# Single-pass adaLN differential-attention kernel with hand-placed semaphores: projection and epilogue work interleaved with the attention loop over five engines

A Trainium2 kernel in raw Bass, reviewed for correctness before it was run.

## The reference

~~~python
import numpy as np
import jax
import jax.numpy as jnp
def _softmax(x, axis=-1):
    return jax.nn.softmax(x, axis=axis)
def _gelu(x):
    return jax.nn.gelu(x, approximate=True)
def _silu(x):
    return jax.nn.silu(x)
def _sigmoid(x):
    return jax.nn.sigmoid(x)
def _layernorm(x, axis=-1, eps=1e-05):
    m = jnp.mean(x, axis=axis, keepdims=True)
    v = jnp.var(x, axis=axis, keepdims=True)
    return (x - m) / jnp.sqrt(v + eps)
def _scatter_add(tgt, idx, src, axis=0):
    return tgt.at[idx].add(src)
def _segment_sum(src, seg, n):
    return jax.ops.segment_sum(src, seg, n)
kernel_name = 'mk_adaln_d1_jaxref_r4_7e2388'
def setup_inputs(seed: int=0):
    np.random.seed(seed)
    _w = jnp.asarray
    def _L0_attn_setup():
        import jax, jax.numpy as jnp
        import numpy as np
        EMBED_DIM = 256
        NUM_HEADS = 16
        DEPTH = 12
        HEAD_DIM = EMBED_DIM // NUM_HEADS // 2
        LAMBDA_INIT = float(0.8 - 0.6 * np.exp(-0.3 * DEPTH))
        B, T = (2, 512)
        key = jax.random.key(seed)
        ks = jax.random.split(key, 10)
        s = 0.02
        return {'query': jax.random.normal(ks[0], (B, T, EMBED_DIM), jnp.float32), 'Wq': jax.random.normal(ks[1], (EMBED_DIM, EMBED_DIM), jnp.float32) * s, 'Wk': jax.random.normal(ks[2], (EMBED_DIM, EMBED_DIM), jnp.float32) * s, 'Wv': jax.random.normal(ks[3], (EMBED_DIM, EMBED_DIM), jnp.float32) * s, 'Wo': jax.random.normal(ks[4], (EMBED_DIM, EMBED_DIM), jnp.float32) * s, 'lambda_q1': jax.random.normal(ks[5], (HEAD_DIM,), jnp.float32) * 0.1, 'lambda_k1': jax.random.normal(ks[6], (HEAD_DIM,), jnp.float32) * 0.1, 'lambda_q2': jax.random.normal(ks[7], (HEAD_DIM,), jnp.float32) * 0.1, 'lambda_k2': jax.random.normal(ks[8], (HEAD_DIM,), jnp.float32) * 0.1, 'subln_w': jnp.ones((2 * HEAD_DIM,), jnp.float32)}
    _L0_attn_in = _L0_attn_setup()
    def _L0_ffn_setup():
        import jax, jax.numpy as jnp
        import numpy as np
        EPS = 1e-05
        @jax.custom_vjp
        def ste_quantize(w):
            scale = jnp.maximum(jnp.mean(jnp.abs(w)), EPS)
            return jnp.clip(jnp.round(w / scale), -1.0, 1.0)
        def _ste_fwd(w):
            return (ste_quantize(w), None)
        def _ste_bwd(_, g):
            return (g,)
        ste_quantize.defvjp(_ste_fwd, _ste_bwd)
        key = jax.random.key(seed)
        k1, k2 = jax.random.split(key)
        x = jax.random.normal(k1, (8, 2048, 256), dtype=jnp.float32)
        weight = jax.random.normal(k2, (256, 256), dtype=jnp.float32) * 0.02
        return {'x': x, 'weight': weight}
    _L0_ffn_in = _L0_ffn_setup()
    _L0_c = _w((lambda *s: np.random.randn(*s).astype(np.float32) * 0.05)(4, 256))
    _L0_wmod = _w((lambda *s: np.random.randn(*s).astype(np.float32) * 0.05)(256, 6 * 256) * 256 ** (-0.5))
    _d = {'L0_attn_query': _L0_attn_in['query'], 'L0_attn_Wq': _L0_attn_in['Wq'], 'L0_attn_Wk': _L0_attn_in['Wk'], 'L0_attn_Wv': _L0_attn_in['Wv'], 'L0_attn_Wo': _L0_attn_in['Wo'], 'L0_attn_lambda_q1': _L0_attn_in['lambda_q1'], 'L0_attn_lambda_k1': _L0_attn_in['lambda_k1'], 'L0_attn_lambda_q2': _L0_attn_in['lambda_q2'], 'L0_attn_lambda_k2': _L0_attn_in['lambda_k2'], 'L0_attn_subln_w': _L0_attn_in['subln_w'], 'L0_ffn_weight': _L0_ffn_in['weight'], 'L0_c': _L0_c, 'L0_wmod': _L0_wmod}
    _x0 = _d['L0_attn_query']
    _d['L0_attn_query'] = jax.random.normal(jax.random.fold_in(jax.random.key(seed), 1), (4, 2048, 256), dtype=_x0.dtype)
    del _x0
    return _d
def reference(L0_attn_query, L0_attn_Wq, L0_attn_Wk, L0_attn_Wv, L0_attn_Wo, L0_attn_lambda_q1, L0_attn_lambda_k1, L0_attn_lambda_q2, L0_attn_lambda_k2, L0_attn_subln_w, L0_ffn_weight, L0_c, L0_wmod):
    def _L0_attn_ref(query, Wq, Wk, Wv, Wo, lambda_q1, lambda_k1, lambda_q2, lambda_k2, subln_w):
        import jax, jax.numpy as jnp
        import numpy as np
        EMBED_DIM = 256
        NUM_HEADS = 16
        DEPTH = 12
        HEAD_DIM = EMBED_DIM // NUM_HEADS // 2
        LAMBDA_INIT = float(0.8 - 0.6 * np.exp(-0.3 * DEPTH))
        B, T = (2, 512)
        Bsz, Tt, E = query.shape
        H, hd = (NUM_HEADS, HEAD_DIM)
        scaling = hd ** (-0.5)
        q = jnp.einsum('bte,fe->btf', query, Wq).reshape(Bsz, Tt, 2 * H, hd).transpose(0, 2, 1, 3)
        k = jnp.einsum('bse,fe->bsf', query, Wk).reshape(Bsz, Tt, 2 * H, hd).transpose(0, 2, 1, 3)
        v = jnp.einsum('bse,fe->bsf', query, Wv).reshape(Bsz, Tt, H, 2 * hd).transpose(0, 2, 1, 3)
        q = q * scaling
        scores = jnp.einsum('bhtd,bhsd->bhts', q, k)
        attn_w = jax.nn.softmax(scores.astype(jnp.float32), axis=-1).astype(q.dtype)
        lam1 = jnp.exp(jnp.sum(lambda_q1 * lambda_k1))
        lam2 = jnp.exp(jnp.sum(lambda_q2 * lambda_k2))
        lam = lam1 - lam2 + LAMBDA_INIT
        aw = attn_w.reshape(Bsz, H, 2, Tt, Tt)
        aw = aw[:, :, 0] - lam * aw[:, :, 1]
        attn = jnp.einsum('bhts,bhsd->bhtd', aw, v)
        x32 = attn.astype(jnp.float32)
        normed = (x32 * jax.lax.rsqrt(jnp.mean(x32 * x32, axis=-1, keepdims=True) + 1e-05)).astype(attn.dtype)
        attn = normed * subln_w
        attn = attn * (1.0 - LAMBDA_INIT)
        out = attn.transpose(0, 2, 1, 3).reshape(Bsz, Tt, H * 2 * hd)
        return jnp.einsum('bte,fe->btf', out, Wo)
    def _L0_ffn_ref(x, weight):
        import jax, jax.numpy as jnp
        import numpy as np
        EPS = 1e-05
        @jax.custom_vjp
        def ste_quantize(w):
            scale = jnp.maximum(jnp.mean(jnp.abs(w)), EPS)
            return jnp.clip(jnp.round(w / scale), -1.0, 1.0)
        def _ste_fwd(w):
            return (ste_quantize(w), None)
        def _ste_bwd(_, g):
            return (g,)
        ste_quantize.defvjp(_ste_fwd, _ste_bwd)
        w_ternary = ste_quantize(weight)
        scale = jnp.maximum(jnp.mean(jnp.abs(weight)), EPS)
        return jnp.einsum('bsi,oi->bso', x, w_ternary * scale)
    x = L0_attn_query
    mod = (_silu(L0_c) @ L0_wmod).reshape(L0_c.shape[0], 6, 1, -1)
    sa, ca, ga, sb, cb, gb = (mod[:, 0], mod[:, 1], mod[:, 2], mod[:, 3], mod[:, 4], mod[:, 5])
    ga = (2 * (ga >= 0) - 1) * jnp.maximum(jnp.abs(ga), 0.25)
    gb = (2 * (gb >= 0) - 1) * jnp.maximum(jnp.abs(gb), 0.25)
    h = _layernorm(x, axis=-1) * (1 + ca) + sa
    x = x + ga * _L0_attn_ref(h, L0_attn_Wq, L0_attn_Wk, L0_attn_Wv, L0_attn_Wo, L0_attn_lambda_q1, L0_attn_lambda_k1, L0_attn_lambda_q2, L0_attn_lambda_k2, L0_attn_subln_w)
    h = _layernorm(x, axis=-1) * (1 + cb) + sb
    x = x + gb * _L0_ffn_ref(h, L0_ffn_weight)
    return x
_drawn_inputs = setup_inputs
def setup_inputs(seed=0):
    import zlib
    import numpy as np
    out = dict(_drawn_inputs(seed))
    spreads = {'L0_attn_subln_w': (1.0, 0.6)}
    factors = {'L0_attn_Wq': 4.673,
     'L0_attn_Wk': 4.588,
     'L0_attn_Wv': 4.17,
     'L0_attn_Wo': 4.221,
     'L0_attn_lambda_q1': 8.0,
     'L0_attn_lambda_k1': 8.0,
     'L0_attn_lambda_q2': 8.0,
     'L0_attn_lambda_k2': 8.0}
    for name, (base, spread) in spreads.items():
        noise = np.random.default_rng([zlib.crc32(name.encode()), seed]).standard_normal(out[name].shape)
        drawn = base * np.exp(spread * noise) if base else spread * noise
        out[name] = jnp.asarray(drawn.astype(out[name].dtype))
    for name, factor in factors.items():
        out[name] = (out[name] * factor).astype(out[name].dtype)
    return out
~~~

## The kernel

A first version; none has passed the check yet.

The kernel computes the whole adaLN block: modulation, layernorm, differential attention, output projection, second layernorm and ternary FFN. Queries and keys are split into three bf16 parts so that scores keep near-fp32 accuracy, and the row maximum is subtracted through three extra contraction rows. While batch `b` runs attention, the PE, Vector and Pool streams also carry projection steps for batch `b+1` and epilogue steps for batch `b-1`, spread over the eight segments of a body. All ordering is by explicit counting semaphores.

~~~python
from contextlib import ExitStack
import numpy as np
import concourse.bass as bass
from concourse import mybir
ALU = mybir.AluOpType
ACT = mybir.ActivationFunctionType
AX = mybir.AxisListType
F32 = mybir.dt.float32
BF16 = mybir.dt.bfloat16
P = 128
def wait_alone(eng, sem, value, passed):
    eng.wait_ge(sem, value)
    eng.sem_inc(passed, 1)
class Chain:
    def __init__(self, eng, sem, start, passed=None):
        self.eng, self.sem, self.start, self.count, self.passed = eng, sem, start, 0, passed
    def then(self, instruction):
        self.count += 1
        instruction.then_inc(self.sem, 1)
        self.eng.wait_ge(self.sem, self.start + self.count)
        if self.passed:
            self.eng.sem_inc(self.passed, 1)
def adaln_diff_attention(nc, x, wqT, wkT, wvT, woT, lq1, lk1, lq2, lk2, subln, wfT, cT, wmod, out):
    B, T, E = x.shape
    HD = lq1.shape[0]
    VD = 2 * HD
    NH = E // VD
    NS = 2 * NH
    NG = NS // 4
    CH = 512
    NC = T // CH
    NB = T // P
    BPC = CH // P
    EC = E // P
    PAIRS = 2
    SLOTS = 3
    PRING = 4
    LAG = 2
    VW = 32
    PARTS = 3
    UNITS = NC * NB
    BODY = 2 * UNITS
    SEGS = 2 * NC
    GP = NG // 2
    assert GP == NC
    QK_ROWS = [(0, 0), (0, 1), (1, 0), (1, 1), (0, 2), (2, 0)]
    KQ = HD * len(QK_ROWS)
    KS_ROWS = KQ + PARTS
    LAMBDA_INIT = float(0.8 - 0.6 * np.exp(-0.3 * 12))
    SCALING = float(np.float32(HD ** -0.5))
    EPS = 1e-5
    A_STEPS, E_STEPS = 8, 6
    S_LINKS, E_LINKS = 7, 6
    GROUP_LOADS = 2 * 2 * len(QK_ROWS) + 2 + 1
    ROW_LOADS = 2 * 2 * len(QK_ROWS)
    DMA = 16
    q_scr = nc.dram_tensor("q_scr", [B, PARTS, E, T], BF16, kind="Internal").ap()
    k_scr = nc.dram_tensor("k_scr", [B, PARTS, E, T], BF16, kind="Internal").ap()
    v_scr = nc.dram_tensor("v_scr", [B, NG, P, NB, 2 * VW], F32, kind="Internal").ap()
    m_scr = nc.dram_tensor("m_scr", [B, PARTS, NS, T], BF16, kind="Internal").ap()
    attn_scr = nc.dram_tensor("attn_scr", [B, E, T], F32, kind="Internal").ap()
    mod_scr = nc.dram_tensor("mod_scr", [B, 6, E], F32, kind="Internal").ap()
    with ExitStack() as ctx:
        def sb(name, shape, dt=F32):
            return ctx.enter_context(nc.sbuf_tensor(name, shape, dt))
        def sem(name):
            return ctx.enter_context(nc.semaphore(name))
        ident = sb("ident", [P, P])
        ones = sb("ones", [P, P])
        neg_half = sb("neg_half", [P, 16])
        wq, wk, wv, wo, wf = (sb(f"w_{n}", [P, EC, E]) for n in ("q", "k", "v", "o", "f"))
        wmod_sb = sb("wmod_sb", [P, EC, 6 * E])
        c_sb = sb("c_sb", [P, EC, B])
        c_exp = sb("c_exp", [P, EC, B])
        silu = sb("silu", [P, EC, B])
        mod_sb = sb("mod_sb", [B, 6, E])
        gate_abs = sb("gate_abs", [B, E])
        gate_sign = sb("gate_sign", [B, E])
        w_sum = sb("w_sum", [P, 1])
        w_scale = sb("w_scale", [P, 1])
        w_half = sb("w_half", [P, 2])
        w_low = sb("w_low", [P, EC, E])
        lam_in = sb("lam_in", [P, 4, HD])
        lam_prod = sb("lam_prod", [P, 2, HD])
        lam_sum = sb("lam_sum", [P, 2])
        lam_exp = sb("lam_exp", [P, 2])
        coef = sb("coef", [P, 1])
        subln_sb = sb("subln_sb", [2 * 32, VD])
        keys = [sb(f"keys{i}", [P, PAIRS, T], BF16) for i in range(2)]
        queries = [sb(f"queries{i}", [P, PAIRS, T], BF16) for i in range(2)]
        values = [sb(f"values{i}", [P, NB, 2, VW]) for i in range(2)]
        probs = sb("probs", [P, PRING, PAIRS, 2, CH])
        seg_t = sb("seg_t", [P, CH // 32, 32])
        seg_r = sb("seg_r", [P, CH // 32])
        seg_rc = sb("seg_rc", [P, CH // 32])
        seg_w = sb("seg_w", [P, CH // 32, VD])
        seg_w2 = sb("seg_w2", [64, CH // 32, VD])
        seg_d = sb("seg_d", [64, CH // 32, VD])
        seg_sq = sb("seg_sq", [64, CH // 32, VD])
        seg_ss = sb("seg_ss", [64, CH // 32])
        seg_ms = sb("seg_ms", [64, CH // 32])
        seg_rs = sb("seg_rs", [64, CH // 32])
        seg_n = sb("seg_n", [64, CH // 32, VD])
        seg_a = sb("seg_a", [32, CH // 32, 2 * VD])
        seg_o = sb("seg_o", [32, CH])
        a_x = sb("a_x", [P, BPC, E])
        a_cols = sb("a_cols", [P, 2, EC])
        stats = sb("stats", [P, BPC, 6])
        moments = sb("moments", [P, BPC, 2])
        a_ve = sb("a_ve", [P, BPC])
        a_rstd = sb("a_rstd", [P, BPC])
        normed = sb("normed", [P, BPC, E])
        a_hT = sb("a_hT", [P, EC, CH])
        a_qk = sb("a_qk", [P, 4, CH])
        a_rest = sb("a_rest", [P, CH])
        a_parts = sb("a_parts", [P, 4, PARTS, CH], BF16)
        a_v = sb("a_v", [P, NG, BPC, 2, VW])
        e_attn = sb("e_attn", [P, EC, CH])
        e_x = sb("e_x", [P, BPC, E])
        e_cols = sb("e_cols", [P, 2, EC])
        e_gate = sb("e_gate", [P, 2, E])
        e_open_t = sb("e_open_t", [P, 1])
        e_tmp = sb("e_tmp", [P, 2, E])
        e_x2 = sb("e_x2", [P, BPC, E])
        e_ve = sb("e_ve", [P, BPC])
        e_rstd = sb("e_rstd", [P, BPC])
        e_hT = sb("e_hT", [P, EC, CH])
        e_y = sb("e_y", [P, BPC, E])
        m_cols = sb("m_cols", [P, NB, NS])
        m_rows = sb("m_rows", [NS, T])
        m_parts = sb("m_parts", [NS, PARTS, T], BF16)
        ps = ctx.enter_context(nc.psum_tensor("ps", [P, 8, 512], F32))
        slots = [ps[:, 2 * s:2 * s + 2, :] for s in range(SLOTS)]
        pv = ps[:, 6, :]
        aux = ps[:, 7, :]
        sp_passed, pool_passed, pe_passed, dve_passed = (sem(f"{e}_passed") for e in ("sp", "pool", "pe", "dve"))
        consts_set = sem("consts_set")
        ident_set = sem("ident_set")
        weights_loaded = sem("weights_loaded")
        small_loaded = sem("small_loaded")
        c_exp_done = sem("c_exp_done")
        start_chain = sem("start_chain")
        silu_done = sem("silu_done")
        mod_product = sem("mod_product")
        mod_done = sem("mod_done")
        mod_stored = sem("mod_stored")
        w_sum_done = sem("w_sum_done")
        w_total = sem("w_total")
        setup_done = sem("setup_done")
        lam_sum_done = sem("lam_sum_done")
        lam_exp_done = sem("lam_exp_done")
        a_loaded = sem("a_loaded")
        a_var = sem("a_var")
        a_rstd_done = sem("a_rstd_done")
        a_normed = sem("a_normed")
        a_product = sem("a_product")
        a_evacuated = sem("a_evacuated")
        a_split = sem("a_split")
        a_pool_chain = sem("a_pool_chain")
        a_chain = sem("a_chain")
        a_stored = sem("a_stored")
        e_loaded = sem("e_loaded")
        e_open = sem("e_open")
        e_product = sem("e_product")
        e_evacuated = sem("e_evacuated")
        e_var = sem("e_var")
        e_rstd_done = sem("e_rstd_done")
        e_normed = sem("e_normed")
        e_chain = sem("e_chain")
        e_stored = sem("e_stored")
        m_open = sem("m_open")
        m_rows_loaded = sem("m_rows_loaded")
        m_scores = sem("m_scores")
        m_reduced = sem("m_reduced")
        m_transposed = sem("m_transposed")
        m_chain = sem("m_chain")
        m_done = sem("m_done")
        m_stored = sem("m_stored")
        group_loaded = [sem(f"group_loaded{i}") for i in range(2)]
        scores_ready = sem("scores_ready")
        exp_done = sem("exp_done")
        pv_done = sem("pv_done")
        pv_read = sem("pv_read")
        s_chain = sem("s_chain")
        s_chain_n = sem("s_chain_n")
        seg_ms_done = sem("seg_ms_done")
        seg_rs_done = sem("seg_rs_done")
        seg_done = sem("seg_done")
        seg_stored = sem("seg_stored")
        block = ctx.enter_context(nc.Block())
        @block.sync
        def _(sp):
            for name, w, src in (("q", wq, wqT), ("k", wk, wkT), ("v", wv, wvT), ("o", wo, woT), ("f", wf, wfT)):
                sp.dma_start(w[:, :, :], src.rearrange("(c p) f -> p c f", p=P)).then_inc(weights_loaded, DMA)
            sp.dma_start(wmod_sb[:, :, :], wmod.rearrange("(c p) f -> p c f", p=P)).then_inc(weights_loaded, DMA)
            sp.dma_start(c_sb[:, :, :], cT.rearrange("(c p) b -> p c b", p=P)).then_inc(small_loaded, DMA)
            for i, v in enumerate((lq1, lk1, lq2, lk2)):
                sp.dma_start(lam_in[:, i, :], v.rearrange("(o d) -> o d", o=1).broadcast_to([P, HD])).then_inc(small_loaded, DMA)
            sp.dma_start(subln_sb[:, :], subln.rearrange("(o d) -> o d", o=1).broadcast_to([64, VD])).then_inc(small_loaded, DMA)
            sp.wait_ge(mod_done, 1)
            sp.dma_start(mod_scr, mod_sb[:, :, :]).then_inc(mod_stored, DMA)
            sp.wait_ge(mod_stored, DMA)
            def inside(value, most, why):
                return nc.s_assert_within(value, 0, most, skip_runtime_bounds_check_because=why)
            def a_loads(b, tc):
                sp.dma_start(a_x[:, :, :], x[bass.ds(b, 1), bass.ds(tc * CH, CH), :].rearrange("o (n p) e -> p (o n) e", p=P)).then_inc(a_loaded, DMA)
                for c in range(EC):
                    sp.dma_start(a_cols[:, :, c], mod_scr[bass.ds(b, 1), 0:2, c * P:(c + 1) * P].rearrange("o k p -> p (o k)"), allow_slow_non_contiguous=True).then_inc(a_loaded, DMA)
            def a_store_qk(job, b, tc, i):
                wait_alone(sp, a_split, job * 4 + i + 1, sp_passed)
                dst = (q_scr, k_scr)[i // 2]
                c = i % 2
                sp.dma_start(dst[bass.ds(b, 1), :, c * P:(c + 1) * P, bass.ds(tc * CH, CH)].rearrange("o s p t -> p (o s) t"),
                             a_parts[:, i, :, :]).then_inc(a_stored, DMA)
            def a_store_v(job, b, tc):
                sp.wait_ge(a_evacuated, (job + 1) * A_STEPS)
                for g in range(NG):
                    sp.dma_start(v_scr[bass.ds(b, 1), g, :, bass.ds(tc * BPC, BPC), :].rearrange("o p n w -> p (o n) w"),
                                 a_v[:, g, :, :, :].rearrange("p n h w -> p n (h w)")).then_inc(a_stored, DMA)
            def a_wait(job):
                wait_alone(sp, a_stored, (job + 1) * (4 + NG) * DMA, sp_passed)
            def e_loads(b, tc):
                for c in range(EC):
                    sp.dma_start(e_attn[:, c, :], attn_scr[bass.ds(b, 1), c * P:(c + 1) * P, bass.ds(tc * CH, CH)].rearrange("o p t -> p (o t)")).then_inc(e_loaded, DMA)
                sp.dma_start(e_x[:, :, :], x[bass.ds(b, 1), bass.ds(tc * CH, CH), :].rearrange("o (n p) e -> p (o n) e", p=P)).then_inc(e_loaded, DMA)
                for c in range(EC):
                    sp.dma_start(e_cols[:, :, c], mod_scr[bass.ds(b, 1), 3:5, c * P:(c + 1) * P].rearrange("o k p -> p (o k)"), allow_slow_non_contiguous=True).then_inc(e_loaded, DMA)
                for i, kind in enumerate((2, 5)):
                    sp.dma_start(e_gate[:, i, :], mod_scr[bass.ds(b, 1), kind, :].broadcast_to([P, E])).then_inc(e_loaded, DMA)
            def e_store(job, b, tc):
                sp.wait_ge(e_evacuated, (job + 1) * E_STEPS)
                sp.dma_start(out[bass.ds(b, 1), bass.ds(tc * CH, CH), :].rearrange("o (n p) e -> p (o n) e", p=P), e_y[:, :, :]).then_inc(e_stored, DMA)
                wait_alone(sp, e_stored, (job + 1) * DMA, sp_passed)
            def rows_of(b, g, buf, loaded):
                for half in range(2):
                    for r, (qp, kp) in enumerate(QK_ROWS):
                        at = 64 * half + HD * r
                        for tile, scr, part in ((queries[buf], q_scr, qp), (keys[buf], k_scr, kp)):
                            src = scr[bass.ds(b, 1), part, bass.ds(g * 4 * HD + half * 2 * HD, 2 * HD), :]
                            sp.dma_start(tile[at:at + HD, :, :], src.rearrange("o (s d) t -> d (o s) t", d=HD)).then_inc(loaded, DMA)
            def group_loads(b, g, buf):
                rows_of(b, g, buf, group_loaded[buf])
                for half in range(2):
                    at = 64 * half + KQ
                    src = m_scr[bass.ds(b, 1), :, bass.ds(g * 4 + half * 2, 2), :]
                    sp.dma_start(queries[buf][at:at + PARTS, :, :], src.rearrange("o i s t -> (o i) s t")).then_inc(group_loaded[buf], DMA)
                src = v_scr[bass.ds(b, 1), bass.ds(g, 1), :, :, :]
                sp.dma_start(values[buf][:, :, :, :].rearrange("p n h w -> p n (h w)"),
                             src.rearrange("o u p n w -> p (o u n) w")).then_inc(group_loaded[buf], DMA)
            with sp.Fori(0, NC) as tc:
                a_loads(0, tc)
                for i in range(4):
                    a_store_qk(tc, 0, tc, i)
                a_store_v(tc, 0, tc)
                a_wait(tc)
            with sp.Fori(0, B) as b:
                with sp.Fori(0, NG) as g:
                    rows_of(b, g, 0, m_rows_loaded)
                    sp.wait_ge(m_scores, (b * NG + g + 1) * (4 * NB))
                sp.wait_ge(m_done, b + 1)
                sp.dma_start(m_scr[bass.ds(b, 1), :, :, :].rearrange("o i s t -> s (o i) t"), m_parts[:, :, :]).then_inc(m_stored, DMA)
                sp.wait_ge(m_stored, (b + 1) * DMA)
                group_loads(b, 0, 0)
                with sp.Fori(0, GP) as gp:
                    body = b * GP + gp
                    ejob = (body + (B - 1) * GP) % (B * GP)
                    group_loads(b, gp * 2 + 1, 1)
                    after, before = (b + 1) % B, (b + B - 1) % B
                    with sp.If(b < B - 1):
                        a_loads(after, gp)
                    with sp.If(b > 0):
                        e_loads(before, gp)
                    for s in range(SEGS):
                        if s in (1, 2):
                            with sp.If(b < B - 1):
                                a_store_qk(body + NC, after, gp, 2 * (s - 1))
                                a_store_qk(body + NC, after, gp, 2 * (s - 1) + 1)
                        if s == 3:
                            with sp.If(b < B - 1):
                                a_store_v(body + NC, after, gp)
                        if s == 7:
                            with sp.If(b > 0):
                                e_store(ejob, before, gp)
                            with sp.If(b < B - 1):
                                a_wait(body + NC)
                        sp.wait_ge(seg_done, body * SEGS + s + 1)
                        sp.dma_start(attn_scr[bass.ds(b, 1), bass.ds((gp * 2 + s // NC) * 32, 32), (s % NC) * CH:(s % NC + 1) * CH].rearrange("o p t -> p (o t)"),
                                     seg_o[:, :]).then_inc(seg_stored, DMA)
                        if s == NC:
                            with sp.If(gp < GP - 1):
                                sp.wait_ge(pv_done, body * BODY + UNITS)
                                group_loads(b, inside(gp * 2 + 2, NG - 1, "inside If(gp < GP - 1)"), 0)
                    sp.wait_ge(seg_stored, (body + 1) * SEGS * DMA)
            with sp.Fori(0, NC) as tc:
                e_loads(B - 1, tc)
                e_store((B - 1) * NC + tc, B - 1, tc)
        @block.gpsimd
        def _(pool):
            nc.gpsimd.memset(ones[:, :], 1.0).then_inc(consts_set, 1)
            nc.gpsimd.memset(neg_half[:, :], -0.5).then_inc(consts_set, 1)
            nc.gpsimd.memset(ident[:, :], 0.0).then_inc(ident_set, 1)
            pool.wait_ge(ident_set, 1)
            nc.gpsimd.affine_select(out=ident[:, :], in_=ident[:, :], compare_op=ALU.not_equal, fill=1.0, base=0,
                                    pattern=[[-1, P]], channel_multiplier=1).then_inc(ident_set, 1)
            for buf in range(2):
                nc.gpsimd.memset(keys[buf][:, :, :], 1.0).then_inc(consts_set, 1)
            nc.gpsimd.memset(a_v[:, :, :, :, :], 0.0).then_inc(consts_set, 1)
            pool.wait_ge(consts_set, 5)
            nc.gpsimd.memset(a_v[:, :, :, :, VD:VD + 1], 1.0).then_inc(consts_set, 1)
            def a_power(job):
                pool.wait_ge(a_var, job + 1)
                nc.gpsimd.tensor_tensor(a_rstd[:, :], a_ve[:, :], neg_half[:, 0:BPC], ALU.pow).then_inc(a_rstd_done, 1)
            def a_split_parts(job, i):
                src = a_qk[:, i, :]
                link = Chain(pool, a_pool_chain, job * 12 + i * 3, pool_passed)
                wait_alone(pool, a_evacuated, job * A_STEPS + 3 + i, pool_passed)
                link.then(nc.gpsimd.tensor_copy(a_parts[:, i, 0, :], src))
                link.then(nc.gpsimd.tensor_tensor(a_rest[:, :], src, a_parts[:, i, 0, :], ALU.subtract))
                link.then(nc.gpsimd.tensor_copy(a_parts[:, i, 1, :], a_rest[:, :]))
                nc.gpsimd.tensor_tensor(a_parts[:, i, 2, :], a_rest[:, :], a_parts[:, i, 1, :], ALU.subtract).then_inc(a_split, 1)
                wait_alone(pool, a_split, job * 4 + i + 1, pool_passed)
            def e_power(job):
                pool.wait_ge(e_var, job + 1)
                nc.gpsimd.tensor_tensor(e_rstd[:, :], e_ve[:, :], neg_half[:, 0:BPC], ALU.pow).then_inc(e_rstd_done, 1)
            with pool.Fori(0, NC) as tc:
                a_power(tc)
                for i in range(4):
                    a_split_parts(tc, i)
            with pool.Fori(0, B) as b:
                with pool.Fori(0, GP) as gp:
                    body = b * GP + gp
                    ejob = (body + (B - 1) * GP) % (B * GP)
                    with pool.If(b < B - 1):
                        a_power(body + NC)
                    for s in range(SEGS):
                        if s in (1, 2):
                            with pool.If(b < B - 1):
                                a_split_parts(body + NC, 2 * (s - 1))
                                a_split_parts(body + NC, 2 * (s - 1) + 1)
                        if s == 5:
                            with pool.If(b > 0):
                                e_power(ejob)
                        pool.wait_ge(seg_ms_done, body * SEGS + s + 1)
                        nc.gpsimd.tensor_tensor(seg_rs[:, :], seg_ms[:, :], neg_half[0:64, :], ALU.pow).then_inc(seg_rs_done, 1)
            with pool.Fori(0, NC) as tc:
                e_power((B - 1) * NC + tc)
        @block.scalar
        def _(act):
            act.wait_ge(small_loaded, 6 * DMA)
            nc.scalar.activation(c_exp[:, :, :], c_sb[:, :, :], ACT.Exp, scale=-1.0).then_inc(c_exp_done, 1)
            act.wait_ge(lam_sum_done, 1)
            nc.scalar.activation(lam_exp[:, :], lam_sum[:, :], ACT.Exp).then_inc(lam_exp_done, 1)
            with act.Fori(0, B * GP) as body:
                for n in range(2 * BODY):
                    u = n // PAIRS
                    act.wait_ge(scores_ready, body * (2 * BODY) + n + 1)
                    if n % PAIRS == 0 and u >= PRING:
                        act.wait_ge(pv_done, body * BODY + u - PRING + 1)
                    nc.scalar.activation(probs[:, u % PRING, n % PAIRS, :, :], slots[n % SLOTS], ACT.Exp).then_inc(exp_done, 1)
        @block.tensor
        def _(pe):
            pe.wait_ge(weights_loaded, 6 * DMA)
            pe.wait_ge(silu_done, 1)
            for k in range(3):
                for c in range(EC):
                    last = nc.tensor.matmul(ps[0:B, k, :], silu[:, c, :], wmod_sb[:, c, k * 512:(k + 1) * 512], start=(c == 0), stop=(c == EC - 1))
            last.then_inc(mod_product, 1)
            pe.wait_ge(w_sum_done, 1)
            pe.wait_ge(consts_set, 6)
            nc.tensor.matmul(ps[:, 3, 0:1], ones[:, :], w_sum[:, :], start=True, stop=True).then_inc(w_total, 1)
            pe.wait_ge(ident_set, 2)
            pe.wait_ge(setup_done, 1)
            def transposes(src, c):
                for n in range(BPC):
                    last = nc.tensor.transpose(aux[:, n * P:(n + 1) * P], src[:, n, c * P:(c + 1) * P], ident[:, :])
                return last
            def token_products(hT, w, n0):
                for n in range(n0, n0 + 2):
                    for c in range(EC):
                        last = nc.tensor.matmul(aux[:, (n - n0) * E:(n - n0 + 1) * E], hT[:, c, n * P:(n + 1) * P], w[:, c, :],
                                                start=(c == 0), stop=(c == EC - 1))
                return last
            def a_step(job, i):
                if i == 0:
                    pe.wait_ge(a_normed, job + 1)
                else:
                    pe.wait_ge(a_evacuated, job * A_STEPS + i)
                if i < 2:
                    last = transposes(normed, i)
                elif i < 6:
                    w = (wq, wk)[(i - 2) // 2]
                    f = (i - 2) % 2
                    for c in range(EC):
                        last = nc.tensor.matmul(aux, w[:, c, f * P:(f + 1) * P], a_hT[:, c, :], start=(c == 0), stop=(c == EC - 1))
                else:
                    last = token_products(a_hT, wv, (i - 6) * 2)
                last.then_inc(a_product, 1)
            def e_step(job, i):
                if i == 0:
                    pe.wait_ge(e_loaded, (job + 1) * 7 * DMA)
                    pe.wait_ge(e_open, job + 1)
                else:
                    pe.wait_ge(e_evacuated, job * E_STEPS + i)
                if i < 2:
                    last = token_products(e_attn, wo, i * 2)
                elif i < 4:
                    pe.wait_ge(e_normed, job + 1)
                    last = transposes(normed, i - 2)
                else:
                    last = token_products(e_hT, wf, (i - 4) * 2)
                last.then_inc(e_product, 1)
            def scores(body, u, n):
                buf, tc, blk = u // UNITS, u // NB % NC, u % NB
                if n >= SLOTS:
                    pe.wait_ge(exp_done, body * (2 * BODY) + n - SLOTS + 1)
                for half in range(2):
                    at = 64 * half
                    last = nc.tensor.matmul(slots[n % SLOTS][:, half, :], keys[buf][at:at + KS_ROWS, n % PAIRS, blk * P:(blk + 1) * P],
                                            queries[buf][at:at + KS_ROWS, n % PAIRS, tc * CH:(tc + 1) * CH], start=True, stop=True)
                last.then_inc(scores_ready, 1)
            def weighted(body, u):
                buf, blk, seg = u // UNITS, u % NB, u // NB
                if blk == 0:
                    pe.wait_ge(pv_read, body * SEGS + seg + 1)
                pe.wait_ge(exp_done, body * (2 * BODY) + PAIRS * (u + 1))
                for pair in range(PAIRS):
                    for half in range(2):
                        j = 32 * (2 * pair + half)
                        last = nc.tensor.matmul(pv[j:j + VW, :], values[buf][:, blk, half, :], probs[:, u % PRING, pair, half, :],
                                                start=(blk == 0), stop=(blk == NB - 1))
                last.then_inc(pv_done, 1)
            with pe.Fori(0, NC) as tc:
                for i in range(A_STEPS):
                    a_step(tc, i)
            with pe.Fori(0, B) as b:
                wait_alone(pe, m_open, b + 1, pe_passed)
                with pe.Fori(0, NG) as g:
                    pe.wait_ge(m_rows_loaded, (b * NG + g + 1) * (ROW_LOADS * DMA))
                    for n in range(4 * NB):
                        head, blk = n // NB, n % NB
                        pair, at = head // 2, 64 * (head % 2)
                        pe.wait_ge(m_reduced, (b * NG + g) * (4 * NB) + n + 1)
                        for k in range(NC):
                            last = nc.tensor.matmul(ps[:, 4 * (n % 2) + k, :], queries[0][at:at + KQ, pair, blk * P:(blk + 1) * P],
                                                    keys[0][at:at + KQ, pair, k * CH:(k + 1) * CH], start=True, stop=True)
                        last.then_inc(m_scores, 1)
                pe.wait_ge(m_reduced, (b + 1) * NG * (4 * NB) + 2)
                for blk in range(NB):
                    last = nc.tensor.transpose(ps[0:NS, blk // BPC, (blk % BPC) * P:(blk % BPC + 1) * P], m_cols[:, blk, :], ident[:, :])
                last.then_inc(m_transposed, 1)
                pe.wait_ge(m_done, b + 1)
                with pe.Fori(0, GP) as gp:
                    body = b * GP + gp
                    ejob = (body + (B - 1) * GP) % (B * GP)
                    for u in range(BODY + LAG):
                        if u < BODY:
                            if u % UNITS == 0:
                                buf = u // UNITS
                                pe.wait_ge(group_loaded[buf], (body + 1) * (GROUP_LOADS * DMA))
                            for n in (PAIRS * u, PAIRS * u + 1):
                                scores(body, u, n)
                        if u >= LAG:
                            weighted(body, u - LAG)
                        if u % 8 == 0 and u >= 8:
                            i = u // 8 - 1
                            if i < A_STEPS:
                                with pe.If(b < B - 1):
                                    a_step(body + NC, i)
                            elif i < A_STEPS + E_STEPS:
                                with pe.If(b > 0):
                                    e_step(ejob, i - A_STEPS)
            with pe.Fori(0, NC) as tc:
                for i in range(E_STEPS):
                    e_step((B - 1) * NC + tc, i)
        @block.vector
        def _(dve):
            V = nc.vector
            link = Chain(dve, start_chain, 0)
            dve.wait_ge(c_exp_done, 1)
            link.then(V.tensor_scalar(c_exp[:, :, :], c_exp[:, :, :], 1.0, None, ALU.add))
            link.then(V.reciprocal(c_exp[:, :, :], c_exp[:, :, :]))
            V.tensor_tensor(silu[:, :, :], c_sb[:, :, :], c_exp[:, :, :], ALU.mult).then_inc(silu_done, 1)
            lam4 = lam_in[:, :, :].rearrange("p (i j) d -> p i j d", j=2)
            link.then(V.tensor_tensor(lam_prod[:, :, :], lam4[:, :, 0, :], lam4[:, :, 1, :], ALU.mult))
            V.tensor_reduce(lam_sum[:, :], lam_prod[:, :, :], axis=AX.X, op=ALU.add).then_inc(lam_sum_done, 1)
            dve.wait_ge(weights_loaded, 6 * DMA)
            V.tensor_reduce(w_sum[:, :], wf[:, :, :], axis=AX.XY, op=ALU.add, apply_absolute_value=True).then_inc(w_sum_done, 1)
            dve.wait_ge(lam_exp_done, 1)
            link.then(V.tensor_scalar(coef[:, :], lam_exp[:, 1:2], lam_exp[:, 0:1], -LAMBDA_INIT, ALU.subtract, ALU.add))
            link.then(V.memset(coef[0:64, :], 1.0))
            dve.wait_ge(mod_product, 1)
            link.then(V.tensor_copy(mod_sb[:, :, :].rearrange("b k e -> b (k e)"), ps[0:B, 0:3, :].rearrange("b k e -> b (k e)")))
            for kind in (1, 4):
                V.tensor_scalar(mod_sb[:, kind, :], mod_sb[:, kind, :], 1.0, None, ALU.add)
            for kind in (2, 5):
                link.then(V.scalar_tensor_tensor(gate_abs[:, :], mod_sb[:, kind, :], -1.0, mod_sb[:, kind, :], ALU.mult, ALU.max))
                V.tensor_scalar(gate_abs[:, :], gate_abs[:, :], 0.25, None, ALU.max)
                link.then(V.tensor_scalar(gate_sign[:, :], mod_sb[:, kind, :], 0.0, 2.0, ALU.is_ge, ALU.mult))
                link.then(V.scalar_tensor_tensor(mod_sb[:, kind, :], gate_sign[:, :], -1.0, gate_abs[:, :], ALU.add, ALU.mult))
            V.tensor_copy(e_open_t[0:B, :], mod_sb[:, 0, 0:1]).then_inc(mod_done, 1)
            dve.wait_ge(w_total, 1)
            link.then(V.tensor_scalar(w_scale[:, :], ps[:, 3, 0:1], 1.0 / (E * E), 1e-5, ALU.mult, ALU.max))
            V.tensor_scalar(w_half[:, 0:1], w_scale[:, :], 0.5, None, ALU.mult)
            link.then(V.tensor_scalar(w_half[:, 1:2], w_scale[:, :], -0.5, None, ALU.mult))
            V.tensor_scalar(w_low[:, :, :], wf[:, :, :], w_half[:, 1:2], w_scale[:, :], ALU.is_lt, ALU.mult)
            link.then(V.tensor_scalar(wf[:, :, :], wf[:, :, :], w_half[:, 0:1], w_scale[:, :], ALU.is_gt, ALU.mult))
            link.then(V.tensor_tensor(wf[:, :, :], wf[:, :, :], w_low[:, :, :], ALU.subtract))
            V.memset(e_open_t[:, :], 0.0).then_inc(pv_read, 1)
            link.then(V.memset(seg_r[:, :], 0.0))
            V.memset(seg_rc[:, :], 0.0).then_inc(m_reduced, 2)
            V.memset(stats[:, 0, :], 0.0).then_inc(setup_done, 1)
            def norm(link, src, ve, rstd, var_sem, rstd_sem, job, done):
                for n in range(BPC):
                    last = V.bn_stats(stats[:, n, :], src[:, n, :])
                link.then(last)
                dve.sem_inc(dve_passed, 1)
                for n in range(BPC):
                    last = V.bn_aggr(moments[:, n, :], stats[:, n, :])
                link.then(last)
                V.tensor_scalar(ve[:, :], moments[:, :, 1], EPS, None, ALU.add).then_inc(var_sem, 1)
                dve.wait_ge(rstd_sem, job + 1)
                for n in range(BPC):
                    last = V.tensor_scalar(normed[:, n, :], src[:, n, :], moments[:, n, 0:1], rstd[:, n:n + 1], ALU.subtract, ALU.mult)
                last.then_inc(done, 1)
            def a_norm(job):
                dve.wait_ge(a_loaded, (job + 1) * 3 * DMA)
                norm(Chain(dve, a_chain, job * 2), a_x, a_ve, a_rstd, a_var, a_rstd_done, job, a_normed)
            def a_evacuate(job, i):
                dve.wait_ge(a_product, job * A_STEPS + i + 1)
                if i < 2:
                    last = V.tensor_scalar(a_hT[:, i, :], aux, a_cols[:, 1, i:i + 1], a_cols[:, 0, i:i + 1], ALU.mult, ALU.add)
                elif i < 6:
                    last = V.tensor_scalar(a_qk[:, i - 2, :], aux, SCALING if i < 4 else 1.0, None, ALU.mult)
                else:
                    for n in range(2):
                        last = V.tensor_copy(a_v[:, :, (i - 6) * 2 + n, :, 0:VD], aux[:, n * E:(n + 1) * E].rearrange("p (g h d) -> p g h d", g=NG, h=2))
                last.then_inc(a_evacuated, 1)
            def e_evacuate(job, i):
                if i == 0:
                    dve.wait_ge(e_loaded, (job + 1) * 7 * DMA)
                    V.tensor_copy(e_open_t[:, :], e_cols[:, 0, 0:1]).then_inc(e_open, 1)
                link = Chain(dve, e_chain, job * E_LINKS + (0, 1, 4, 4, 4, 5)[i])
                dve.wait_ge(e_product, job * E_STEPS + i + 1)
                two = aux.rearrange("p (n e) -> p n e", n=2)
                n0 = (i % 2) * 2
                if i in (2, 3):
                    V.tensor_scalar(e_hT[:, i - 2, :], aux, e_cols[:, 1, i - 2:i - 1], e_cols[:, 0, i - 2:i - 1], ALU.mult, ALU.add).then_inc(e_evacuated, 1)
                    return
                gate, base, dst = (0, e_x, e_x2) if i < 2 else (1, e_x2, e_y)
                link.then(V.tensor_tensor(e_tmp[:, :, :], two, e_gate[:, gate:gate + 1, :].broadcast_to([P, 2, E]), ALU.mult))
                V.tensor_tensor(dst[:, n0:n0 + 2, :], e_tmp[:, :, :], base[:, n0:n0 + 2, :], ALU.add).then_inc(e_evacuated, 1)
                wait_alone(dve, e_evacuated, job * E_STEPS + i + 1, dve_passed)
                if i == 1:
                    norm(link, e_x2, e_ve, e_rstd, e_var, e_rstd_done, job, e_normed)
            def segment(body, s):
                NQ = CH // 32
                link = Chain(dve, s_chain, (body * SEGS + s) * S_LINKS)
                dve.wait_ge(pv_done, body * BODY + (s + 1) * NB)
                V.transpose(seg_t[:, :, :].rearrange("p c d -> p (c d)"), pv).then_inc(pv_read, 1)
                dve.wait_ge(pv_read, body * SEGS + s + 2)
                link.then(V.reciprocal(seg_r[:, :], seg_t[:, :, VD]))
                link.then(V.tensor_scalar(seg_rc[:, :], seg_r[:, :], coef[:, 0:1], None, ALU.mult))
                link.then(V.tensor_tensor(seg_w[:, :, :], seg_t[:, :, 0:VD], seg_rc[:, :].rearrange("p (c o) -> p c o", o=1).broadcast_to([P, NQ, VD]), ALU.mult))
                link.then(V.tensor_copy(seg_w2[:, :, :], seg_w[64:128, :, :]))
                link.then(V.tensor_tensor(seg_d[:, :, :], seg_w[0:64, :, :], seg_w2[:, :, :], ALU.add))
                link.then(V.tensor_tensor(seg_sq[:, :, :], seg_d[:, :, :], seg_d[:, :, :], ALU.mult))
                link.then(V.tensor_reduce(seg_ss[0:64, :], seg_sq[:, :, :], axis=AX.X, op=ALU.add))
                V.tensor_scalar(seg_ms[:, :], seg_ss[0:64, :], 1.0 / VD, EPS, ALU.mult, ALU.add).then_inc(seg_ms_done, 1)
                dve.wait_ge(seg_rs_done, body * SEGS + s + 1)
                V.tensor_tensor(seg_n[:, :, :], seg_d[:, :, :], seg_rs[:, :].rearrange("p (c o) -> p c o", o=1).broadcast_to([64, NQ, VD]), ALU.mult).then_inc(s_chain_n, 1)
                dve.wait_ge(s_chain_n, (body * SEGS + s) * 2 + 1)
                for h in range(2):
                    q = slice(32 * h, 32 * h + 32)
                    last = V.scalar_tensor_tensor(seg_a[:, :, h * VD:(h + 1) * VD], seg_n[q, :, :], 1.0 - LAMBDA_INIT,
                                                  subln_sb[q, :].rearrange("p (o d) -> p o d", o=1).broadcast_to([32, NQ, VD]), ALU.mult, ALU.mult)
                last.then_inc(s_chain_n, 1)
                dve.wait_ge(s_chain_n, (body * SEGS + s) * 2 + 2)
                if s:
                    dve.wait_ge(seg_stored, (body * SEGS + s) * DMA)
                V.transpose(seg_o[:, :], seg_a[:, :, :].rearrange("p c d -> p (c d)")).then_inc(seg_done, 1)
            with dve.Fori(0, NC) as tc:
                a_norm(tc)
                for i in range(A_STEPS):
                    a_evacuate(tc, i)
            with dve.Fori(0, B) as b:
                V.memset(e_open_t[:, :], 0.0).then_inc(m_open, 1)
                with dve.Fori(0, NG) as g:
                    for n in range(4 * NB):
                        head, blk = n // NB, n % NB
                        shead = 2 * (head % 2) + head // 2
                        dve.wait_ge(m_scores, (b * NG + g) * (4 * NB) + n + 1)
                        V.tensor_reduce(m_cols[:, blk, bass.ds(g * 4 + shead, 1)], ps[:, 4 * (n % 2):4 * (n % 2) + 4, :], axis=AX.XY, op=ALU.max).then_inc(m_reduced, 1)
                dve.wait_ge(m_transposed, b + 1)
                link = Chain(dve, m_chain, b * 4)
                link.then(V.tensor_scalar(m_rows[:, :], ps[0:NS, 0:4, :].rearrange("p a b -> p (a b)"), -1.0, None, ALU.mult))
                link.then(V.tensor_copy(m_parts[:, 0, :], m_rows[:, :]))
                link.then(V.tensor_tensor(m_rows[:, :], m_rows[:, :], m_parts[:, 0, :], ALU.subtract))
                link.then(V.tensor_copy(m_parts[:, 1, :], m_rows[:, :]))
                V.tensor_tensor(m_parts[:, 2, :], m_rows[:, :], m_parts[:, 1, :], ALU.subtract).then_inc(m_done, 1)
                with dve.Fori(0, GP) as gp:
                    body = b * GP + gp
                    ejob = (body + (B - 1) * GP) % (B * GP)
                    with dve.If(b < B - 1):
                        a_norm(body + NC)
                    for s in range(SEGS):
                        for i in (2 * s, 2 * s + 1):
                            if i < A_STEPS:
                                with dve.If(b < B - 1):
                                    a_evacuate(body + NC, i)
                            elif i < A_STEPS + E_STEPS:
                                with dve.If(b > 0):
                                    e_evacuate(ejob, i - A_STEPS)
                        segment(body, s)
            with dve.Fori(0, NC) as tc:
                for i in range(E_STEPS):
                    e_evacuate((B - 1) * NC + tc, i)
_OUTS = [((4, 2048, 256), "float32")]
def kernel(**inputs):
    import concourse.bacc as _bacc
    from concourse.bass_utils import run_bass_kernel_spmd as _run
    nc = _bacc.Bacc("TRN2", target_bir_lowering=False, num_devices=1)
    plain = {k: np.asarray(v) for k, v in inputs.items()}
    laid = [
        ("x", plain["L0_attn_query"]),
        ("wqT", plain["L0_attn_Wq"].T), ("wkT", plain["L0_attn_Wk"].T), ("wvT", plain["L0_attn_Wv"].T), ("woT", plain["L0_attn_Wo"].T),
        ("lq1", plain["L0_attn_lambda_q1"]), ("lk1", plain["L0_attn_lambda_k1"]),
        ("lq2", plain["L0_attn_lambda_q2"]), ("lk2", plain["L0_attn_lambda_k2"]),
        ("subln", plain["L0_attn_subln_w"]), ("wfT", plain["L0_ffn_weight"].T),
        ("cT", plain["L0_c"].T), ("wmod", plain["L0_wmod"]),
    ]
    arrays, args = {}, []
    for name, a in laid:
        a = np.ascontiguousarray(a)
        arrays[f"in_{name}_dram"] = a
        args.append(nc.dram_tensor(f"in_{name}_dram", a.shape, mybir.dt.from_np(a.dtype), kind="ExternalInput").ap())
    for i, (shape, dtype) in enumerate(_OUTS):
        args.append(nc.dram_tensor(f"out_{i}_dram", shape, mybir.dt.from_np(np.dtype(dtype)), kind="ExternalOutput").ap())
    adaln_diff_attention(nc, *args)
    r = _run(nc, [arrays], core_ids=[0])
    return r.results[0]["out_0_dram"]
~~~

## The check

The check is the build for the chip, then a run in the instruction-level simulator with its race detector on. The run must end, and the outputs must be finite and agree with the reference within bounds. The ways it can end:

A. it passes
B. a data race: two accesses to the same memory (SBUF, PSUM or DRAM) that nothing orders, a PSUM bank conflict among them
C. a semaphore race: a wait that different increments can meet, or an increment or clear that is not ordered with a wait and can change what the wait sees
D. deadlock or hang: instructions wait on each other for ever, whether the build finds the cycle, the simulator stops, or the run times out
E. NaN or inf turns up in an output or on the way
F. wrong values: finite, but they differ from the reference by more than the check allows
G. a read of memory that was never written or still holds another tile's data, or an access out of bounds
H. the build refuses the kernel: no space, an operand or instruction that the hardware rules do not allow, or a check of the builder such as low-precision accumulation
I. the chip stops the program with an error

## The review, before the run

**Cross-engine order inside a body (most risk).** Vector, per segment `s`, first runs steps `(2 * s, 2 * s + 1)` and then `segment(body, s)`. Pool, per segment, runs its extra work and then waits on `seg_ms_done`.

- Projection steps: evacuations 2,3 fall in s=1 and 4,5 in s=2. Pool's `if s in (1, 2)` splits need counts `job * A_STEPS + 3 + i`, produced in the same `s` before the segment. This is consistent.
- Epilogue steps: with `A_STEPS` = 8, steps 8 and 9 fall in s=4, so `e_evacuate(ejob, 0)` and `e_evacuate(ejob, 1)` precede `segment(body, 4)`. Step 1 calls `norm`, which increments `e_var` and then stops at `dve.wait_ge(rstd_sem, job + 1)`, that is `e_rstd_done`.
- `e_rstd_done` is incremented only by Pool's `e_power`, placed under `if s == 5`. To get there Pool must finish s=4, whose `pool.wait_ge(seg_ms_done, body * SEGS + s + 1)` needs a fifth increment in this body.
- That increment is inside `segment(body, 4)`, behind Vector's wait.

Numbers for b=1, gp=0 (body 4, ejob 0): `seg_ms_done` stands at 36 and Pool wants 37. `e_rstd_done` stands at 0 and Vector wants 1. Neither semaphore has a seed or another incrementer. PE then stops at the next `pv_read` wait, ACT stops behind it, and SP stops at its `seg_done` wait behind Vector. For b=0 the `If(b > 0)` skips this, so the first batch runs clean.

**Second weak place, later.** `if s:` skips the `seg_stored` wait at s=0. For b<3, `a_norm` waits on `a_loaded`, whose DMA SP issues after its end-of-body `seg_stored` wait. For b=3 there is no `a_norm`, and `group_loaded[0]` was filled earlier, at `s == NC`. Segment 0 of gp≥1 therefore rewrites `seg_o` with nothing ordering it after the last store. Execution would have to pass b=1 to reach it.

**Checked and found sound**
- Load counts: `GROUP_LOADS` 24+2+1 = 27, `ROW_LOADS` 24, 3 per A load, 7 per E load, 12 stores per A job. Each buffer gets four group loads per batch, matching `body + 1`.
- Score slots: 256 % 3 = 1, so n=0 of the next body reuses the slot of n=255. `weighted(127)` waited for every exp first.
- `probs` ring: for u<4 the new `scores_ready` follows all old weighted matmuls in PE order.
- Buffer 0 refill waits on `pv_done` at `UNITS`; buffer 1 follows SP's end-of-body wait.
- Max phase: `m_reduced` seeded with 2 covers the two bank halves; `m_open` and `m_done` fence the banks. `shead` = 2·half + pair matches the load order.
- `pv`: four accumulation groups share bank 6 in separate quadrants. The Trainium skill's PSUM page makes the cleared region bank × quadrant, so each `start` is independent.
- `aux`: two sequential groups; the first is complete before the second starts.
- Chains: `S_LINKS` 7, `E_LINKS` 6 with starts (0,1,4,4,4,5), 12 per Pool job; all match.
- `normed` shared by A and E: each rewrite follows the evacuation of the transposes that read it.
- `keys` ones rows, `a_v` zero and one columns: set before first use through `consts_set` and `a_split`.
- Two-input Vector operations start both SBUF inputs on the same partition; `seg_w2` exists for that.
- SBUF sums to roughly 206 KiB against about 208 usable: tight, but it fits.
- Numerics: strict ±0.5 thresholds equal round-half-even here; the coefficient is lam2−lam1−init; gates match the reference.

**Smaller doubts.** `wf` is rewritten right after the `w_low` read, and `stats[:, 0, :]` after its memset; in-order Vector execution should cover both. `then_inc(m_reduced, 2)` and Pool `ALU.pow` are mild build risks.

Least trusted: Pool's `if s == 5` placement of `e_power`.

A 2%, B 8%, C 2%, D 79%, E 1%, F 1%, G 1%, H 5%, I 1%.
Forecast: D

## The result

The version failed with a data race.

~~~text
RaceCondition: Single-core race (core 0)
WRITE(stats) without proper synchronization with prior op WRITE(stats) which is DVE instruction #30, but this WRITE is only synchronized with DVE instructions through #28.
Prior Instruction I-5481 : DVE Memset out=[dt.float32@stats_set:[[24, 128], [1, 6]]] mode=Const constant=0  update:S[setup_done]++1
Current Instruction I-5494 : DVE BNStats wait:S[a_loaded]>=R[DVE_tmp_5491] out=[dt.float32@stats_set:[[24, 128], [1, 6]]] in=[dt.float32@a_x_set:[[1024, 128], [1, 256]]] 
~~~

## The repair

A later version passed the same check. Against the failing version:

~~~diff
--- before.py
+++ after.py
@@ -256,7 +256,7 @@
             with sp.Fori(0, B) as b:
                 with sp.Fori(0, NG) as g:
                     rows_of(b, g, 0, m_rows_loaded)
-                    sp.wait_ge(m_scores, (b * NG + g + 1) * (4 * NB))
+                    wait_alone(sp, m_scores, (b * NG + g + 1) * (4 * NB), sp_passed)
                 sp.wait_ge(m_done, b + 1)
                 sp.dma_start(m_scr[bass.ds(b, 1), :, :, :].rearrange("o i s t -> s (o i) t"), m_parts[:, :, :]).then_inc(m_stored, DMA)
                 sp.wait_ge(m_stored, (b + 1) * DMA)
@@ -290,7 +290,7 @@
                             with sp.If(gp < GP - 1):
                                 sp.wait_ge(pv_done, body * BODY + UNITS)
                                 group_loads(b, inside(gp * 2 + 2, NG - 1, "inside If(gp < GP - 1)"), 0)
-                    sp.wait_ge(seg_stored, (body + 1) * SEGS * DMA)
+                    wait_alone(sp, seg_stored, (body + 1) * SEGS * DMA, sp_passed)
             with sp.Fori(0, NC) as tc:
                 e_loads(B - 1, tc)
                 e_store((B - 1) * NC + tc, B - 1, tc)
@@ -337,7 +337,7 @@
                             with pool.If(b < B - 1):
                                 a_split_parts(body + NC, 2 * (s - 1))
                                 a_split_parts(body + NC, 2 * (s - 1) + 1)
-                        if s == 5:
+                        if s == A_STEPS // 2:
                             with pool.If(b > 0):
                                 e_power(ejob)
                         pool.wait_ge(seg_ms_done, body * SEGS + s + 1)
@@ -448,7 +448,7 @@
                 for blk in range(NB):
                     last = nc.tensor.transpose(ps[0:NS, blk // BPC, (blk % BPC) * P:(blk % BPC + 1) * P], m_cols[:, blk, :], ident[:, :])
                 last.then_inc(m_transposed, 1)
-                pe.wait_ge(m_done, b + 1)
+                wait_alone(pe, m_done, b + 1, pe_passed)
                 with pe.Fori(0, GP) as gp:
                     body = b * GP + gp
                     ejob = (body + (B - 1) * GP) % (B * GP)
@@ -509,6 +509,7 @@
             link.then(V.memset(seg_r[:, :], 0.0))
             V.memset(seg_rc[:, :], 0.0).then_inc(m_reduced, 2)
             V.memset(stats[:, 0, :], 0.0).then_inc(setup_done, 1)
+            dve.wait_ge(setup_done, 1)
             def norm(link, src, ve, rstd, var_sem, rstd_sem, job, done):
                 for n in range(BPC):
                     last = V.bn_stats(stats[:, n, :], src[:, n, :])
@@ -577,6 +578,9 @@
                 dve.wait_ge(s_chain_n, (body * SEGS + s) * 2 + 2)
                 if s:
                     dve.wait_ge(seg_stored, (body * SEGS + s) * DMA)
+                else:
+                    with dve.If(body > 0):
+                        wait_alone(dve, seg_stored, body * (SEGS * DMA), dve_passed)
                 V.transpose(seg_o[:, :], seg_a[:, :, :].rearrange("p c d -> p (c d)")).then_inc(seg_done, 1)
             with dve.Fori(0, NC) as tc:
                 a_norm(tc)
~~~

## Which parts matter

Each of these was run through the same check:

- the repair without its part at lines 259 to 259 (from `sp.wait_ge(m_scores, (b * NG + g + 1) * (4 * NB))`) of the failing version: passed the check
- the repair without its part at lines 293 to 293 (from `sp.wait_ge(seg_stored, (body + 1) * SEGS * DMA)`) of the failing version: passed the check
- the repair without its part at lines 451 to 451 (from `pe.wait_ge(m_done, b + 1)`) of the failing version: passed the check
- only the part of the repair at lines 512 to 512 (from `def norm(link, src, ve, rstd, var_sem, rstd_sem, job, done):`) of the failing version: deadlocked ("DeadlockException: Deadlock detected! / simulate(): machine quiescent with 10 timeline(s) still parked — deadlock: /   core 0 I-1163: parked on SemWait { wait: SyncWait { sync_type: semaphore, id: 154, ant_name: Some("seg_ms_done"), wait_mode: sem_ge_reg, wait_value: None, wait_reg: Some("Pool_tmp_1160") }, receive_overhead_ns: 35 }")
- the repair without its part at lines 340 to 340 (from `if s == 5:`) of the failing version: deadlocked ("DeadlockException: Deadlock detected! / simulate(): machine quiescent with 10 timeline(s) still parked — deadlock: /   core 0 I-1165: parked on SemWait { wait: SyncWait { sync_type: semaphore, id: 154, ant_name: Some("seg_ms_done"), wait_mode: sem_ge_reg, wait_value: None, wait_reg: Some("Pool_tmp_1162") }, receive_overhead_ns: 35 }")
- the repair without its part at lines 580 to 580 (from `V.transpose(seg_o[:, :], seg_a[:, :, :].rearrange("p c d -> p (c d)"))`) of the failing version: failed with a data race ("RaceCondition: Single-core race (core 0) / WRITE(seg_o) without proper synchronization with prior op READ(seg_o) that updates seg_stored to 1664, but this WRITE only waited on seg_stored >= 1648. The prior op is SDMA packets on HWDGE queue of SP (qSPDynamicHW) engines 0,1,2,3,4,5,6,7,8,9,10,11,12,13,14,15 (#1929 on engine 0). / Prior Instruction I-818 :  SP DMACopy out=[dt.float32@attn_scr_set:R[SP_tmp_816][[2048, 32], [1, 512]], R64[SP_bcreg1_lo:SP_bcreg1_hi]] in=[dt.float32@seg_o_set:[[512, 32], [1, 512]], R64[SP_bcreg1_lo:SP_bcreg1_hi]] queue=qSPDynam")

## Why

**The fault.** The last Vector instruction of the setup is `V.memset(stats[:, 0, :], 0.0).then_inc(setup_done, 1)`. Vector never waits on `setup_done`; only PE does, in `pe.wait_ge(setup_done, 1)`. The next Vector work is `a_norm(tc)`, which waits on `a_loaded` and then runs `V.bn_stats(stats[:, n, :], src[:, n, :])`. At `n` = 0 this writes the bytes the memset wrote.

**How the numbers in the message arise.** Counting Vector setup instructions in code order:

- The `V.tensor_copy(e_open_t[0:B, :], ...)` that raises `mod_done` is #20.
- `link.then(V.memset(seg_r[:, :], 0.0))` is #28.
- The `seg_rc` memset is #29.
- The `stats` memset is #30.

`Chain.then` waits on its own increment, so Vector is synchronized through #28. The two memsets after it carry increments that Vector does not await.

The `a_loaded` wait adds nothing. Its DMAs are issued by SP after `sp.wait_ge(mod_done, 1)` and the `mod_stored` wait, and those reach back only to #20. The tool's message agrees: the prior write is #30, and synchronization reaches "through #28". The accused `bn_stats` is the first one after the setup, in the first A job.

**What removes it.** The added `dve.wait_ge(setup_done, 1)` makes Vector wait for the memset's own completion increment before any `bn_stats`. This is a real ordering of the two writes, not a way round the checker. With only this part applied, the run no longer reports `stats` and goes on to a deadlock.

**Second fault: deadlock.**

- In Vector's code order, at s=4, `e_evacuate(ejob, 1)` calls `norm`, which waits on `e_rstd_done`. `segment(body, 4)`, which raises `seg_ms_done`, comes after that wait.
- In Pool's code order, the s=4 wait on `seg_ms_done` comes first. `e_power`, which raises `e_rstd_done`, comes after it under `if s == 5`.

Each increment thus lies behind its own engine's wait for the other increment. `A_STEPS // 2` is 4, so the repair puts `e_power` ahead of Pool's s=4 wait. The repair without this part deadlocked, with a timeline parked on `seg_ms_done`.

**Third fault: race on `seg_o`.** The `if s:` skips the `seg_stored` wait at s=0. The run without this part reports a read that takes `seg_stored` to 1664 = 13·8·16, which is the last store of body 12. The write had waited only for 1648 = (12·8+7)·16, the wait at s=7 of body 12. So the write is s=0 of body 13, in the last batch, where no `a_norm` waits on loads that follow SP's end-of-body wait. The added `else` branch supplies the missing wait.

**What is not needed singly.** The `wait_alone` changes for `m_scores`, for `seg_stored` on SP and for `m_done` on PE each passed when left out singly. Leaving all three out together was not run.

**What the evidence does not settle.** The full repair without the `setup_done` wait was not run, but the failing version shows the fault without it. The deadlock message gives a register instead of a value, so the body in which it stops comes from reading the code.

## On a chip

This is not shown by any run. The Trainium skill's page "VectorE: DVE Perf Modes" says the drain between Vector instructions is not a data-visibility fence and reports stale same-engine reads after writes, but it measures no write after write. If the memset's write landed after that of the first `bn_stats` and before `bn_aggr` read it, it would corrupt the layernorm statistics of the first 128 tokens. The deadlock behind it follows from the waits in the code and would hang a chip too.

## The review in hindsight

The review found the place and dismissed it: "`stats[:, 0, :]` after its memset; in-order Vector execution should cover both." It assumed that issue order on one engine orders two writes to the same bytes. The other half of that sentence, `wf` written after the `w_low` read, was not contradicted: the version that passed keeps it without a wait. The kernel's own `Chain.then`, which waits on the instruction's own increment after each instruction given to it, shows that this order is not taken for granted. Asking who waits on `setup_done` would have found only PE, and tracing `a_loaded` back would have reached only `mod_done`, ten instructions before the memset.

The forecast of a deadlock rested on a real fault. The Pool–Vector cycle at s=4 was traced correctly and the partial-repair runs confirm it, as they do the `seg_o` race in the last batch. Both come later: the deadlock needs b=1, while the `stats` race stops the run in the first A job. The question was which failure comes first, and the earlier one had been put under "Smaller doubts".

## What to carry to other kernels

In hand-synchronized code, treat two Vector instructions, the first of which writes bytes that the second reads or writes, like a cross-engine pair: name the wait or explicit drain on that engine which covers the first, or count the pair as unordered. Look hardest at the end of a setup section, where an instruction that carries an increment for another engine may follow the last self-wait. When work is interleaved by step number, write out both engines' code order around each wait and check that the two increments do not each sit behind a wait for the other. When a version has several faults, rank them by when the run reaches them.
